# A change to a kernel

A Trainium2 kernel in Tile. Each change is traced through the code before it is run; then its result is given, and at the end why.

## The kernel

This version passes the check below.

~~~python
from contextlib import ExitStack
import concourse.bass as bass
import concourse.tile as tile
from concourse import mybir
from concourse.masks import make_identity, make_upper_triangular
from concourse._compat import with_exitstack
F32 = mybir.dt.float32
AF = mybir.ActivationFunctionType
ALU = mybir.AluOpType
AX = mybir.AxisListType
PSUM = bass.MemoryType.PSUM
P = 128
D = 512
KC = D // P
H = 16
DK = 64
DV = 128
M = 64
HG = 4
NG = H // HG
NQ = 4
FF = 2048
NFB = FF // P
NPB = NFB // 2
NSET = NFB // 4
HD = D // 2
TQ = 2 * P
EPS = 1e-5
CLAMP = 32.0
@with_exitstack
def gated_slot_attention_ffn_kernel(
    ctx: ExitStack,
    tc: tile.TileContext,
    x: bass.AP,
    wq: bass.AP,
    wk: bass.AP,
    wv: bass.AP,
    wg: bass.AP,
    ws: bass.AP,
    wo: bass.AP,
    gnw: bass.AP,
    w1: bass.AP,
    w2: bass.AP,
    w3: bass.AP,
    had: bass.AP,
    out: bass.AP,
):
    nc = tc.nc
    B, T, _ = x.shape
    NCB = T // P
    NCH = B * NCB
    of = out.rearrange("b t d -> (b t) d")
    NBLK = NCB // 4
    const = ctx.enter_context(tc.tile_pool(name="const", bufs=1))
    small = ctx.enter_context(tc.tile_pool(name="small", bufs=4))
    ident = const.tile([P, P], F32, name="ident")
    make_identity(nc, ident)
    causal = const.tile([P, P], F32, name="causal")
    make_upper_triangular(nc, causal, val=1.0, diag=True)
    mhalf = const.tile([P, 2 * NQ], F32, name="mhalf")
    nc.gpsimd.memset(mhalf, -0.5)
    gn = const.tile([P, 1], F32, name="gn")
    nc.sync.dma_start(out=gn, in_=gnw.rearrange("(p o) -> p o", o=1))
    causal4 = const.tile([P, NQ, P], F32, name="causal4")
    for i in range(NQ):
        nc.gpsimd.tensor_copy(causal4[:, i, :], causal)
    causal_b = causal4.rearrange("p (o q) t -> p o q t", o=1).to_broadcast([P, 2, NQ, P])
    def row_stats(src):
        st = small.tile([P, 6], F32, name="st")
        nc.vector.bn_stats(st, src)
        mv = small.tile([P, 2], F32, name="mv")
        nc.vector.bn_aggr(mv, st)
        rs = small.tile([P, 1], F32, name="lrs")
        nc.gpsimd.tensor_scalar(rs, mv[:, 1:2], 1.0, EPS, ALU.mult, ALU.add)
        nc.gpsimd.tensor_tensor(rs, rs, mhalf[:, 0:1], ALU.pow)
        return mv[:, 0:1], rs
    def normalize(t, stats):
        nc.vector.tensor_scalar(t, t, *stats, ALU.subtract, ALU.mult)
    LEFT = {1: 0, 2: 1, 3: 6, 4: 2, 5: 3, 6: 4, 7: 5}
    RIGHT = {1: 0, 2: 1, 3: 2, 4: 6, 5: 3, 6: 4, 7: 5}
    SUM = {1: "c1", 6: "c1", 7: "c1", 4: "c1", 5: "c2", 3: "c2", 2: "c3"}
    dram = ctx.enter_context(tc.tile_pool(name="dram", bufs=1, space=bass.MemoryType.DRAM))
    w2s = [dram.tile([P, 7, HD], F32, name=f"w2s{hb}") for hb in range(NPB)]
    w13s = [dram.tile([P, 7, 7, 2, P], F32, name=f"w13s{p}") for p in range(NSET)]
    fxd = [dram.tile([P, 7, 7, 2 * P], F32, name=f"fxd{j}") for j in range(NBLK)]
    yb = dram.tile([P, 7, 2, 2, 2 * P], F32, name="yb")
    yd = [dram.tile([P, D], F32, name=f"yd{n}") for n in range(NCH)]
    with ExitStack() as att:
        wp = att.enter_context(tc.tile_pool(name="wp", bufs=1))
        xp = att.enter_context(tc.tile_pool(name="xp", bufs=2))
        yp = att.enter_context(tc.tile_pool(name="yp", bufs=8))
        wpo = att.enter_context(tc.tile_pool(name="wpo", bufs=1))
        keep = att.enter_context(tc.tile_pool(name="keep", bufs=1))
        c2 = att.enter_context(tc.tile_pool(name="c2", bufs=2))
        c1 = att.enter_context(tc.tile_pool(name="c1", bufs=1))
        hp = att.enter_context(tc.tile_pool(name="hp", bufs=1))
        pps = att.enter_context(tc.tile_pool(name="pps", bufs=1, space=PSUM))
        pch = att.enter_context(tc.tile_pool(name="pch", bufs=1, space=PSUM))
        ps = [pps.tile([P, 2, 512], F32, name=f"ps{i}") for i in range(2)]
        def bank(at, width=P):
            return ps[at // 2][:, at % 2].rearrange("p (i t) -> p i t", t=width)
        def banks(at, width=P):
            return ps[at // 2].rearrange("p b (i t) -> p b i t", t=width)
        def flat(at):
            return ps[at // 2].rearrange("p b (i t) -> p (b i) t", t=P)
        hk = keep.tile([P, NQ, M], F32, name="hk")
        hv = keep.tile([P, NQ, DV], F32, name="hv")
        zc = keep.tile([1, NQ, P], F32, name="zc")
        xd = [dram.tile([P, 7, 2, P], F32, name=f"xd{n}") for n in range(NCB)]
        PAIRS = [(i, j, slice(j * DK, (j + 1) * DK)) for i in range(NQ) for j in range(2)]
        OPENS = (1, 2, 5)
        class Weights:
            def __init__(self, name, parts, raw=None, pool=wp):
                width = sum(p[1] for p in parts)
                self.t = pool.tile([P, 7, 2, width], F32, name=name)
                self.low = c1.tile([P, 2, width], F32, name="low", tag="low")
                self.raw = raw
                at = 0
                for src, n in parts:
                    for (i, j), dst in (
                        ((0, 0), self.t[:, 0]), ((0, 1), self.t[:, 1]), ((1, 1), self.t[:, 2]), ((1, 0), self.low),
                    ):
                        nc.sync.dma_start(
                            out=dst[:, :, at : at + n],
                            in_=src(j)[:, i * n : (i + 1) * n].rearrange("(c p) f -> p c f", p=P),
                        )
                    at += n
            def sums(self, k):
                t, low = self.t, self.low
                if k == 0:
                    if self.raw is not None:
                        self.raw(t[:, 0:3])
                        self.raw(low)
                    nc.vector.tensor_tensor(t[:, 3], low, t[:, 2], ALU.add)
                elif k == 1:
                    nc.vector.tensor_tensor(t[:, 5], t[:, 0], low, ALU.subtract)
                elif k == 2:
                    nc.vector.tensor_tensor(t[:, 4], t[:, 3], t[:, 0], ALU.subtract)
                else:
                    nc.vector.tensor_tensor(t[:, 6], t[:, 1], t[:, 4], ALU.subtract)
        def rows_of(src, g, width):
            return lambda j: src[j * HD : (j + 1) * HD, g * width : (g + 1) * width]
        def load_qks(g):
            return Weights("wqks", [(rows_of(a, g, HG * DK), P) for a in (wq, wk, ws)])
        def load_vg(g):
            return Weights("wvg", [(rows_of(a, g, HG * DV), HD) for a in (wv, wg)])
        def load_o(g):
            def scaled(a):
                nc.gpsimd.tensor_scalar(a, a, gn, 0.5, ALU.mult, ALU.mult)
            at = g * HG * DV
            return Weights("wo_", [(lambda j: wo[at + 2 * j * DV : at + (2 * j + 2) * DV, :], HD)], scaled, wpo)
        def right_factor(dst, tp):
            nc.scalar.copy(dst[:, 0:2].rearrange("p s c t -> p (s c) t"), tp[:, 0:4])
            nc.scalar.copy(dst[:, 2], tp[:, 6:8])
            b12 = tp[:, 4:6]
            nc.vector.tensor_tensor(dst[:, 3], b12, dst[:, 0], ALU.subtract)
            nc.vector.tensor_tensor(dst[:, 5], dst[:, 2], b12, ALU.subtract)
            nc.gpsimd.tensor_tensor(dst[:, 4], dst[:, 2], dst[:, 3], ALU.subtract)
            nc.gpsimd.tensor_tensor(dst[:, 6], dst[:, 1], dst[:, 4], ALU.subtract)
        class Unit:
            def __init__(self, width, multiply):
                self.multiply, self.kept = multiply, {}
                for c in ("c1", "c2", "c3"):
                    t = pch.tile([P, 512], F32, name=c, tag=c, bufs=2 if c == "c1" else 1)
                    setattr(self, c, t[:, 0:width])
            def sum(self, k):
                return getattr(self, SUM[k])
            def product(self, k):
                self.multiply(self.sum(k), k)
            def into(self, t, k):
                s = self.sum(k)
                if k in (1, 5, 6):
                    width = s.shape[1]
                    self.kept[k] = c1.tile([P, 512], F32, name=f"kept{k}")[:, 0:width]
                    nc.scalar.copy(self.kept[k], s)
                elif k == 4:
                    nc.scalar.copy(t[:, 2], s)
                else:
                    to, other = {2: (0, 1), 7: (3, 5), 3: (1, 6)}[k]
                    nc.vector.tensor_tensor(t[:, to], s, self.kept[other], ALU.add)
        class Step:
            def __init__(self, g, n):
                self.g, self.n, self.first, self.final = g, n, n == 0, n == NCB - 1
            def load_x(self):
                self.xb = xp.tile([P, 7, 2, P], F32, name="xb")
                if self.g:
                    nc.sync.dma_start(out=self.xb, in_=xd[self.n])
                    return
                self.xin = []
                for b in range(2):
                    t = yp.tile([P, D], F32, name="xin", tag="rows")
                    nc.sync.dma_start(out=t, in_=x[b, self.n * P : (self.n + 1) * P, :])
                    self.xin.append(t)
            def make_x(self):
                if self.g:
                    return
                tp = flat(0)
                for b in range(2):
                    for c in range(KC):
                        nc.tensor.transpose(tp[:, b * KC + c, :], self.xin[b][:, c * P : (c + 1) * P], ident)
                right_factor(self.xb, tp)
                nc.sync.dma_start(out=xd[self.n], in_=self.xb)
            def q(self, k):
                if k == 1:
                    self.t1 = c1.tile([P, NQ, 3 * P], F32, name="t1")
                    self.uq = Unit(3 * P, self.multiply_q)
                self.uq.product(k)
                self.uq.into(self.t1, k)
            def multiply_q(self, out, k):
                wt = w["qks"].t
                for c in range(2):
                    xk, wk_ = self.xb[:, RIGHT[k], c, :], wt[:, LEFT[k], c, :]
                    for i in range(3):
                        a, b = (wk_[:, i * P : (i + 1) * P], xk) if i < 2 else (xk, wk_[:, 2 * P :])
                        nc.tensor.matmul(
                            out[:, i * P : (i + 1) * P], lhsT=a, rhs=b,
                            start=(k in OPENS and c == 0 and i == 0), stop=(c == 1), skip_group_check=True,
                        )
            def exp_s(self):
                self.e = c2.tile([P, NQ, P], F32, name="e")
                if self.first:
                    self.e2 = self.e
                else:
                    self.e2 = c1.tile([P, NQ, P], F32, name="e2")
                nc.vector.tensor_scalar(self.e2, self.t1[:, :, 2 * P :], -CLAMP, CLAMP, ALU.max, ALU.min)
                nc.scalar.activation(self.e, self.e2, AF.Exp)
                if not self.first:
                    nc.scalar.activation(self.e2, self.e2, AF.Exp)
                    nc.gpsimd.tensor_tensor(self.e2[0:1], self.e2[0:1], zc, ALU.add)
            def v(self, k):
                if k == 1:
                    self.t2 = c2.tile([P, NQ, 512], F32, name="t2")
                    self.uv = Unit(512, self.multiply_v)
                self.uv.product(k)
                if k != 3:
                    self.uv.into(self.t2, k)
            def multiply_v(self, out, k):
                for c in range(2):
                    nc.tensor.matmul(
                        out, lhsT=self.xb[:, RIGHT[k], c, :], rhs=w["vg"].t[:, LEFT[k], c, :],
                        start=(k in OPENS and c == 0), stop=(c == 1), skip_group_check=True,
                    )
            def value(self, i, j):
                return self.t2[:, i, j * DV : (j + 1) * DV]
            def tanh(self):
                self.th = c1.tile([P, NQ, HD], F32, name="th", tag="big")
                nc.scalar.activation(self.th, self.t2[:, :, HD:], AF.Tanh, scale=0.5)
            def silu(self):
                gate = self.t2[:, :, HD:]
                nc.vector.scalar_tensor_tensor(gate, self.th, 1.0, gate, ALU.add, ALU.mult)
            def k_e_transposed(self):
                tp = flat(2)
                for i in range(NQ):
                    nc.tensor.transpose(tp[:, i, :], self.t1[:, i, P : 2 * P], ident)
                for i in range(NQ):
                    nc.tensor.transpose(tp[:, NQ + i, :], self.e[:, i, :], ident)
                self.ke = c1.tile([P, 2 * NQ, P], F32, name="ke")
                nc.scalar.copy(self.ke, tp)
            def running_sum(self):
                nc.tensor.matmul(bank(0), lhsT=causal, rhs=self.e2, start=True, stop=True)
                z = c1.tile([P, NQ, P], F32, name="z")
                nc.scalar.copy(z, bank(0))
                self.z = z
                if not self.final:
                    nc.sync.dma_start(out=zc, in_=z[P - 1 : P])
                self.iz = c1.tile([P, NQ, P], F32, name="iz")
                self.reciprocal(0)
            def reciprocal(self, half):
                h = slice(2 * half, 2 * half + 2)
                nc.vector.reciprocal(self.iz[:, h], self.z[:, h])
            def scores(self):
                aa, pn = banks(2), banks(0, M)
                q, k = self.t1[:, :, 0:P], self.t1[:, :, P : 2 * P]
                for i, j, h in PAIRS:
                    nc.tensor.matmul(aa[:, j, i], lhsT=k[h, i], rhs=q[h, i], start=True, stop=True)
                if not self.first:
                    for i, j, h in PAIRS:
                        nc.tensor.matmul(
                            pn[:, j, i], lhsT=q[h, i], rhs=hk[h, i, :],
                            start=(i == 0), stop=False, skip_group_check=True,
                        )
                self.a1 = c1.tile([P, 2, NQ, P], F32, name="a1", tag="a")
                nc.vector.tensor_tensor(self.a1, aa, causal_b, ALU.mult)
            def slots(self):
                pn = banks(0, M)
                for i, j, _ in PAIRS:
                    for th in (slice(0, DK), slice(DK, P)):
                        nc.tensor.matmul(
                            pn[th, j, i], lhsT=self.a1[:, j, i, th], rhs=self.e[:, i, j * M : (j + 1) * M],
                            start=self.first, stop=True, skip_group_check=True,
                        )
                if not self.final:
                    pk = bank(2, M)
                    for i, j, h in PAIRS:
                        nc.tensor.matmul(
                            pk[h, i], lhsT=self.ke[:, i, h], rhs=self.e[:, i, h], start=True, stop=True,
                        )
                    if self.first:
                        nc.scalar.copy(hk, pk[:, 0:NQ])
                    else:
                        nc.vector.tensor_tensor(hk, hk, pk[:, 0:NQ], ALU.add)
                self.r = r = c1.tile([P, NQ, 2 * M], F32, name="r")
                nc.vector.tensor_tensor(
                    r.rearrange("p q (j m) -> p j q m", j=2), pn[:, :, 0:NQ],
                    self.iz.rearrange("p q (j m) -> p j q m", j=2), ALU.mult,
                )
                self.r8 = r.rearrange("p q (j m) -> p (q j) m", j=2)
                mx = small.tile([P, 2 * NQ], F32, name="mx")
                nc.vector.tensor_reduce(mx, self.r8, AX.X, ALU.max)
                mxb = mx.rearrange("p (h o) -> p h o", o=1).to_broadcast([P, 2 * NQ, M])
                nc.vector.tensor_tensor(self.r8, self.r8, mxb, ALU.subtract)
                nc.scalar.activation(r, r, AF.Exp, scale=DK**-0.5)
            def softmax_sum(self):
                self.sm = small.tile([P, 2 * NQ], F32, name="sm")
                nc.vector.tensor_reduce(self.sm, self.r8, AX.X, ALU.add)
                nc.vector.reciprocal(self.sm, self.sm)
                nc.gpsimd.tensor_tensor(self.r, self.r, self.iz, ALU.mult)
            def softmax_end(self):
                smb = self.sm.rearrange("p (h o) -> p h o", o=1).to_broadcast([P, 2 * NQ, M])
                nc.vector.tensor_tensor(self.r8, self.r8, smb, ALU.mult)
            def r_transposed(self):
                for i in range(NQ):
                    nc.tensor.transpose(bank(0)[:, i, :], self.r[:, i, :], ident)
                self.rT = c1.tile([P, NQ, P], F32, name="rT")
                nc.scalar.copy(self.rT, bank(0))
            def scores2(self):
                aa, po = banks(2), banks(0)
                for i, j, h in PAIRS:
                    nc.tensor.matmul(
                        aa[:, j, i], lhsT=self.ke[h, NQ + i, :], rhs=self.rT[h, i, :], start=True, stop=True,
                    )
                if not self.first:
                    for i, j, h in PAIRS:
                        nc.tensor.matmul(
                            po[:, j, i], lhsT=self.rT[h, i, :], rhs=hv[h, i, :],
                            start=(i == 0), stop=False, skip_group_check=True,
                        )
                self.a2 = c1.tile([P, 2, NQ, P], F32, name="a2", tag="a")
                nc.vector.tensor_tensor(self.a2, aa, causal_b, ALU.mult)
            def values(self):
                po, pv = banks(0), bank(2)
                for i, j, _ in PAIRS:
                    for th in (slice(0, DK), slice(DK, P)):
                        nc.tensor.matmul(
                            po[th, j, i], lhsT=self.a2[:, j, i, th], rhs=self.value(i, j),
                            start=self.first, stop=True, skip_group_check=True,
                        )
                if not self.final:
                    for i, j, h in PAIRS:
                        nc.tensor.matmul(
                            pv[h, i], lhsT=self.e[:, i, h], rhs=self.value(i, j), start=True, stop=True,
                        )
                sq = c1.tile([P, 2, NQ, DV], F32, name="sq", tag="big")
                nc.scalar.activation(sq, po, AF.Square)
                self.gj = self.t2[:, :, HD:].rearrange("p q (j d) -> p j q d", d=DV)
                nc.vector.tensor_tensor(self.gj, po, self.gj, ALU.mult)
                if not self.final:
                    if self.first:
                        nc.scalar.copy(hv, pv)
                    else:
                        nc.vector.tensor_tensor(hv, hv, pv, ALU.add)
                ss = small.tile([P, 2 * NQ], F32, name="ss")
                nc.vector.tensor_reduce(ss, sq.rearrange("p j q d -> p (j q) d"), AX.X, ALU.add)
                nc.gpsimd.tensor_scalar(ss, ss, 1.0 / DV, EPS, ALU.mult, ALU.add)
                nc.gpsimd.tensor_tensor(ss, ss, mhalf, ALU.pow)
                ssb = ss.rearrange("p (j q o) -> p j q o", j=2, o=1).to_broadcast([P, 2, NQ, DV])
                nc.gpsimd.tensor_tensor(self.gj, self.gj, ssb, ALU.mult)
            def load_rows(self):
                self.rows = []
                for b in range(2):
                    t = yp.tile([P, D], F32, name="rows", tag="rows")
                    n = self.n
                    nc.sync.dma_start(out=t, in_=yd[b * NCB + n] if self.g else x[b, n * P : (n + 1) * P, :])
                    self.rows.append(t)
            def o_transposed(self):
                tp = flat(2)
                for b in range(2):
                    for i in range(2):
                        for j in range(2):
                            at = HD + j * DV
                            nc.tensor.transpose(
                                tp[:, b * 4 + i * 2 + j, :], self.t2[:, 2 * i + b, at : at + DV], ident
                            )
                self.ob = c1.tile([P, 7, 2, P], F32, name="ob")
                right_factor(self.ob, tp)
            def o(self, k):
                if k == 1:
                    self.uo = Unit(HD, self.multiply_o)
                self.uo.product(k)
                to = {1: (0, 0), 2: (0, 0), 5: (1, 1), 6: (0, 1), 3: (0, 1), 7: (1, 1), 4: (1, 0)}[k]
                y_ = self.rows[to[1]][:, to[0] * HD : (to[0] + 1) * HD]
                nc.vector.tensor_tensor(y_, self.uo.sum(k), y_, ALU.add)
            def multiply_o(self, out, k):
                for c in range(2):
                    nc.tensor.matmul(
                        out, lhsT=self.ob[:, RIGHT[k], c, :], rhs=w["o"].t[:, LEFT[k], c, :],
                        start=(k in OPENS and c == 0), stop=(c == 1), skip_group_check=True,
                    )
            def row_stats(self):
                if self.g == NG - 1:
                    self.stats = [row_stats(t) for t in self.rows]
            def store_rows(self):
                for b in range(2):
                    if self.g == NG - 1:
                        normalize(self.rows[b], self.stats[b])
                    nc.sync.dma_start(out=yd[b * NCB + self.n], in_=self.rows[b])
        hm = hp.tile([P, P], F32, name="hm")
        nc.sync.dma_start(out=hm, in_=had)
        def load_row(src, at):
            t = yp.tile([P, D], F32, name="raw", tag="rows")
            nc.sync.dma_start(out=t, in_=src[at * P : (at + 1) * P])
            return t
        def first_sums(eng, dst, a11, a12, a21, a22):
            eng.tensor_tensor(dst[:, 0], a21, a22, ALU.add)
            eng.tensor_tensor(dst[:, 2], a11, a21, ALU.subtract)
            eng.tensor_tensor(dst[:, 1], dst[:, 0], a11, ALU.subtract)
            eng.tensor_tensor(dst[:, 3], a12, dst[:, 1], ALU.subtract)
        def second_sums(eng, dst, b11, b12, b21, b22):
            eng.tensor_tensor(dst[0], b12, b11, ALU.subtract)
            eng.tensor_tensor(dst[2], b22, b12, ALU.subtract)
            eng.tensor_tensor(dst[1], b22, dst[0], ALU.subtract)
            eng.tensor_tensor(dst[3], b21, dst[1], ALU.subtract)
        def up_weights():
            todo = [(p, i, half) for p in range(NSET) for i in range(2) for half in range(2)]
            def load(p, i, half):
                return [load_row((w1, w3)[i], p + NSET * (2 * half + q)) for q in range(2)]
            def inner(d, src, at, n):
                t = hp.tile([P, 4, 2, P], F32, name="inner", tag="h3", bufs=4)[:, :, 0:n]
                first_sums(nc.vector, t, *(src(r, c) for r in range(2) for c in range(2)))
                o = d[:, at : at + n].rearrange("p m k t -> p k m t")
                for c in range(2):
                    nc.sync.dma_start(out=o[:, c], in_=src(0, c))
                nc.sync.dma_start(out=o[:, 2], in_=src(1, 1))
                for k in range(4):
                    nc.sync.dma_start(out=o[:, 3 + k], in_=t[:, k])
            def inners(d, wt, outer):
                inner(d, lambda r, c: wt[:, 0, r, :, c], 0, 2)
                yield
                inner(d, lambda r, c: wt[:, 1, r, 1:2, c], 2, 1)
                yield
                inner(d, lambda r, c: outer[:, 0:2, r, c], 3, 2)
                yield
                inner(d, lambda r, c: outer[:, 2:4, r, c], 5, 2)
            raws, rest = load(*todo[0]), iter(())
            both = hp.tile([P, 2, 2, 2, 2, 2, P], F32, name="both", tag="h1")
            for n, (p, i, half) in enumerate(todo):
                next(rest, None)
                yield
                wt = both[:, n // 2 % 2]
                tp = ps[1].rearrange("p q (c t) -> p q c t", t=P)
                for q in range(2):
                    for c in range(KC):
                        nc.tensor.transpose(tp[:, q, c], raws[q][:, c * P : (c + 1) * P], ident)
                nc.scalar.copy(wt[:, half].rearrange("p i a b t -> p i (a b) t"), tp)
                next(rest, None)
                yield
                next(rest, None)
                if half:
                    outer = hp.tile([P, 4, 2, 2, P], F32, name="outer", tag="h2")
                    first_sums(nc.vector, outer, *(wt[:, r, :, c] for r in range(2) for c in range(2)))
                    rest = inners(w13s[p][:, :, :, i], wt, outer)
                yield
                if n + 1 < len(todo):
                    raws = load(*todo[n + 1])
                yield
            for _ in rest:
                yield
        def down_weights():
            for pair in ((0, 2), (1, 3)):
                wh = hp.tile([P, 2, NFB, P], F32, name="wh", tag="h1")
                t0 = None
                def product(n):
                    nc.tensor.matmul(bank(0), lhsT=hm, rhs=t0, start=True, stop=True)
                    nc.scalar.copy(wh[:, n // 4, n % 4 * 4 : n % 4 * 4 + 4], bank(0))
                def load(n):
                    t = yp.tile([P, D], F32, name="raw", tag="rows")
                    at = n % 4 * D
                    nc.sync.dma_start(out=t, in_=w2[pair[n // 4] * P : (pair[n // 4] + 1) * P, at : at + D])
                    return t
                raw = load(0)
                for n in range(8):
                    if n:
                        product(n - 1)
                    yield
                    for c in range(4):
                        nc.tensor.transpose(bank(2)[:, c, :], raw[:, c * P : (c + 1) * P], ident)
                    t0 = hp.tile([P, 4, P], F32, name="t0", tag="h3", bufs=4)
                    nc.scalar.copy(t0, bank(2))
                    yield
                    yield
                    if n < 7:
                        raw = load(n + 1)
                    yield
                product(7)
                for i in range(2):
                    ping = hp.tile([P, NFB, P], F32, name="ping", tag="h2")
                    for s in range(4):
                        src, dst = (wh[:, i], ping) if s % 2 == 0 else (ping, wh[:, i])
                        a = src.rearrange("p (a two s) d -> p a two s d", two=2, s=1 << s)
                        o = dst.rearrange("p (a two s) d -> p a two s d", two=2, s=1 << s)
                        nc.vector.tensor_tensor(o[:, :, 0], a[:, :, 0], a[:, :, 1], ALU.add)
                        nc.vector.tensor_tensor(o[:, :, 1], a[:, :, 0], a[:, :, 1], ALU.subtract)
                        yield
                j = pair[0] * P
                for hb in range(NPB):
                    b11, b21, b12, b22 = (wh[:, i, hb + h * NPB] for i in range(2) for h in range(2))
                    t = hp.tile([P, 4, P], F32, name="t", tag="h3", bufs=4)
                    nc.vector.tensor_tensor(t[:, 0], b12, b11, ALU.subtract)
                    nc.gpsimd.tensor_tensor(t[:, 2], b22, b12, ALU.subtract)
                    nc.vector.tensor_tensor(t[:, 1], b22, t[:, 0], ALU.subtract)
                    nc.gpsimd.tensor_tensor(t[:, 3], b21, t[:, 1], ALU.subtract)
                    o = w2s[hb][:, :, j : j + P]
                    for at, b in enumerate((b11, b21, b22)):
                        nc.sync.dma_start(out=o[:, at], in_=b)
                    nc.sync.dma_start(out=o[:, 3:7], in_=t)
                    if hb % 2:
                        yield
        def rows_transposed(step):
            n = step.n
            if n % 4 == 0:
                y["T"] = hp.tile([P, KC, 2, 2, TQ], F32, name="yT", tag="h1")
            tp = flat(0)
            for b in range(2):
                for c in range(KC):
                    nc.tensor.transpose(tp[:, b * KC + c, :], step.rows[b][:, c * P : (c + 1) * P], ident)
            at = n % 2 * P
            for b in range(2):
                nc.scalar.copy(y["T"][:, :, b, n % 4 // 2, at : at + P], tp[:, b * KC : (b + 1) * KC])
        def block(j):
            b11, b12, b21, b22 = (y["T"][:, 2 * r : 2 * r + 2, c] for r in range(2) for c in range(2))
            def tile_(name):
                return hp.tile([P, 2, 2, TQ], F32, name=name, tag="h3", bufs=4)
            halves = hp.tile([P, 2, 4, TQ], F32, name="halves", tag="h2")
            made = []
            def inner(m, src):
                t = halves[:, len(made) % 2]
                made.append(m)
                second_sums(nc.vector, [t[:, k] for k in range(4)], *(src[:, r, c] for r in range(2) for c in range(2)))
                o = fxd[j][:, m]
                nc.sync.dma_start(out=o[:, 0:2], in_=src[:, :, 0])
                nc.sync.dma_start(out=o[:, 2], in_=src[:, 1, 1])
                nc.sync.dma_start(out=o[:, 3:7], in_=t)
            t1, t2, t3, t4 = (tile_(f"y{k}") for k in (1, 2, 3, 4))
            second_sums(nc.gpsimd, (t1, t2, t3, t4), b11, b12, b21, b22)
            for m, src in enumerate((b11, b21, b22, t1, t2, t3, t4)):
                if m == 3:
                    yield
                inner(m, src)
                yield
        def work():
            for _ in range(4):
                yield
            yield from up_weights()
            while not y["second"]:
                yield
            yield from down_weights()
        y = {"second": False}
        pieces = [work()]
        steps = [Step(g, n) for g in range(NG) for n in range(NCB)]
        w, nw = {}, {}
        def run(new, now, before, old):
            def do(step, name, *args):
                if step is not None:
                    getattr(step, name)(*args)
            g = now.g if now is not None else NG
            last = now is not None and now.final and g + 1 < NG
            o_last = old is not None and old.final and old.g + 1 < NG
            opens = now is not None and now.first
            o_opens = o_last or now is steps[0]
            if opens:
                w["qks"] = nw.pop("qks")
            do(now, "q", 1)
            do(old, "o", 3)
            if new is not steps[1]:
                do(new, "load_x")
            do(old, "o", 6)
            do(now, "q", 5)
            do(old, "o", 7)
            do(new, "make_x")
            y["second"] = new is not None and new.g > 0
            next(pieces[0], None)
            if opens:
                nw["vg"].sums(0)
            do(now, "q", 2)
            do(old, "o", 4)
            if o_last:
                nw["o"] = load_o(old.g + 1)
            do(old, "row_stats")
            next(pieces[0], None)
            if opens:
                nw["vg"].sums(1)
            do(now, "q", 6)
            if opens:
                nw["vg"].sums(2)
            do(now, "q", 3)
            next(pieces[0], None)
            do(old, "store_rows")
            do(before, "r_transposed")
            do(now, "q", 7)
            do(before, "scores2")
            if opens:
                nw["vg"].sums(3)
            do(now, "q", 4)
            if last:
                nw["qks"] = load_qks(g + 1)
            do(now, "exp_s")
            if opens:
                w["vg"] = nw.pop("vg")
            do(now, "v", 1)
            do(before, "load_rows")
            do(before, "values")
            do(now, "v", 5)
            if o_opens:
                nw["o"].sums(0)
            do(now, "running_sum")
            do(now, "v", 2)
            if o_opens:
                nw["o"].sums(1)
            do(now, "k_e_transposed")
            do(now, "v", 6)
            if last:
                nw["qks"].sums(0)
            do(now, "scores")
            do(now, "reciprocal", 1)
            do(now, "v", 7)
            if o_opens:
                nw["o"].sums(2)
            do(now, "slots")
            do(now, "v", 3)
            if now is not None:
                now.uv.into(now.t2, 3)
            do(now, "softmax_sum")
            do(before, "o_transposed")
            do(now, "softmax_end")
            do(now, "v", 4)
            if last:
                nw["vg"] = load_vg(g + 1)
                nw["qks"].sums(1)
            do(now, "tanh")
            if o_opens:
                nw["o"].sums(3)
            if before is not None and before.first:
                w["o"] = nw.pop("o")
            do(before, "o", 1)
            if last:
                nw["qks"].sums(2)
            do(before, "o", 5)
            do(now, "silu")
            do(before, "o", 2)
            if last:
                nw["qks"].sums(3)
            next(pieces[0], None)
            if old is not None and old.g == NG - 1 and old.n < NCB - 4:
                rows_transposed(old)
                if old.n % 4 == 3:
                    pieces[0] = block(old.n // 4)
        with tc.manual_schedule(
            engines={mybir.EngineType.PE, mybir.EngineType.DVE, mybir.EngineType.Activation, mybir.EngineType.Pool}
        ):
            steps[0].load_x()
            nw["qks"] = load_qks(0)
            steps[1].load_x()
            nw["vg"] = load_vg(0)
            nw["o"] = load_o(0)
            steps[0].make_x()
            for k in range(4):
                nw["qks"].sums(k)
            N = len(steps)
            for i in range(N + 2):
                run(*(steps[j] if 0 <= j < N else None for j in (i + 1, i, i - 1, i - 2)))
            for _ in pieces[0]:
                pass
    xp = ctx.enter_context(tc.tile_pool(name="fxb", bufs=1, reuse_waits="tile"))
    wp = ctx.enter_context(tc.tile_pool(name="fw13", bufs=2, reuse_waits="tile"))
    ap_ = ctx.enter_context(tc.tile_pool(name="facc", bufs=4, reuse_waits="tile"))
    hp = ctx.enter_context(tc.tile_pool(name="fhid", bufs=2, reuse_waits="tile"))
    w2p = ctx.enter_context(tc.tile_pool(name="fw2", bufs=2, reuse_waits="tile"))
    rp = ctx.enter_context(tc.tile_pool(name="fres", bufs=1, reuse_waits="tile"))
    pdn = ctx.enter_context(tc.tile_pool(name="pdn", bufs=1, reuse_waits="tile", space=PSUM))
    pup = ctx.enter_context(tc.tile_pool(name="pup", bufs=1, reuse_waits="tile", space=PSUM))
    NU = NBLK * NSET
    OUTER = (1, 2, 5, 3, 6, 7, 4)
    DELAY = 9
    INNER = (1, 5, 6, 2, 7, 3, 4)
    BLOCK = {1: 0, 2: 0, 5: 3, 7: 3, 6: 1, 3: 1, 4: 2}
    ENDS = (2, 7, 3, 4)
    def sums(pool, width, name):
        return {c: pool.tile([P, width], F32, name=name + c, tag=c, bufs=2 if c == "c1" else 1) for c in ("c1", "c2", "c3")}
    xb = {}
    def load_x(blk, at):
        xb[at] = xp.tile([P, 7, TQ], F32, name=f"xb{at}")
        nc.sync.dma_start(out=xb[at], in_=fxd[blk][:, at])
    def load_w(u, i):
        t = wp.tile([P, 7, 2, P], F32, name="w13")
        nc.sync.dma_start(out=t, in_=w13s[u % NSET][:, LEFT[OUTER[i]]])
        return t
    later = []
    def after(slots, f):
        later.append([slots, f])
    def slot():
        for e in later:
            e[0] -= 1
        for e in [e for e in later if e[0] <= 0]:
            later.remove(e)
            e[1]()
    def silu(h, at, src):
        a21 = h["a21"]
        hid = h["hid"]
        place = {11: hid[:, :, 0], 21: hid[:, :, 1], 22: hid[:, :, 2], 12: a21}[at]
        o = place.rearrange("p i (j t) -> p i j t", j=2)
        v = src.rearrange("p (i j) t -> p i j t", j=2)
        gate, lin = v[:, :, :, 0:TQ], v[:, :, :, TQ:]
        nc.scalar.activation(o, gate, AF.Silu)
        def piece(i):
            nc.gpsimd.tensor_tensor(o[:, i], o[:, i], lin[:, i], ALU.mult)
            if at == 12:
                nc.gpsimd.tensor_tensor(hid[:, i, 5], hid[:, i, 0], a21[:, i], ALU.subtract)
            elif at == 22:
                nc.gpsimd.tensor_tensor(hid[:, i, 3], a21[:, i], hid[:, i, 2], ALU.add)
                nc.gpsimd.tensor_tensor(hid[:, i, 4], hid[:, i, 3], hid[:, i, 0], ALU.subtract)
            elif at == 21:
                nc.gpsimd.tensor_tensor(hid[:, i, 6], hid[:, i, 1], hid[:, i, 4], ALU.subtract)
        for i in range(2):
            after(2 + i, lambda i=i: piece(i))
    def up(u, h):
        blk, p = divmod(u, NSET)
        h["hid"] = hp.tile([P, 2, 7, 2 * TQ], F32, name="hid")
        h["a21"] = hp.tile([P, 2, 2 * TQ], F32, name="a21", bufs=1)
        t = {}
        def add(into, s, b, first=None):
            nc.vector.tensor_tensor(into[:, b], s, (into if first is None else first)[:, b], ALU.add)
        for i, m in enumerate(OUTER):
            w, left, right = ws.pop(0), LEFT, xb[RIGHT[m]]
            if i < 6 or u + 1 < NU:
                ws.append(load_w(u + (i + 1) // 7, (i + 1) % 7))
            to, first = {5: ("v", None), 3: ("w", "v"), 1: ("u", None), 2: ("x", "u")}.get(m, ("u", "u"))
            if to not in t:
                t[to] = ap_.tile([P, 4, 2 * TQ], F32, name="acc_" + to, tag="acc")
            if i == 3:
                h["w2"] = w2p.tile([P, 2, 7, HD], F32, name="w2t")
                for j in range(2):
                    nc.sync.dma_start(out=h["w2"][:, j], in_=w2s[p + j * NSET])
            c = sums(pup, 2 * TQ, "u")
            for k in INNER:
                s = c[SUM[k]]
                for j in range(2):
                    nc.tensor.matmul(
                        s[:, j * TQ : (j + 1) * TQ], lhsT=w[:, LEFT[k], j, :], rhs=right[:, RIGHT[k], :],
                        start=(k in (1, 2, 5) and j == 0), stop=True, skip_group_check=True,
                    )
                b = BLOCK[k]
                if k in (1, 5, 6, 4):
                    if first is None:
                        nc.scalar.copy(t[to][:, b], s)
                    else:
                        add(t[to], s, b, t[first])
                else:
                    add(t[to], s, b)
                if m in (6, 7) and k in ENDS:
                    o = t["w" if m == 6 else "v"][:, b]
                    nc.gpsimd.tensor_tensor(o, o, t["u"][:, b], ALU.add)
                if k == 4:
                    if p == NSET - 1 and blk + 1 < NBLK:
                        load_x(blk + 1, RIGHT[m])
                    if m in (2, 6, 7, 4):
                        at, src = {2: (11, "x"), 6: (12, "w"), 7: (22, "v"), 4: (21, "u")}[m]
                        silu(h, at, t[src])
                yield
    def down(u, h):
        blk, p = divmod(u, NSET)
        for k in range(4):
            if p == 0:
                for i in range(2):
                    r = rp.tile([P, D], F32, name="res", tag=f"res{i}{k}")
                    nc.sync.dma_start(out=r, in_=yd[i * NCB + blk * 4 + k])
                    res[i, k] = r
            c = sums(pdn, HD, "d")
            for m in INNER:
                s = c[SUM[m]]
                for i in range(2):
                    nc.tensor.matmul(
                        s, lhsT=h["hid"][:, i, LEFT[m], k * P : (k + 1) * P], rhs=h["w2"][:, i, RIGHT[m], :],
                        start=(m in (1, 2, 5) and i == 0), stop=(i == 1), skip_group_check=True,
                    )
                i, j = divmod(BLOCK[m], 2)
                r = res[i, k][:, j * HD : (j + 1) * HD]
                nc.vector.tensor_tensor(r, s, r, ALU.add)
                yield
            if p == NSET - 1:
                rows = [(res[i, k], i * NCB + blk * 4 + k) for i in range(2)]
                stats = [row_stats(t) for t, _ in rows]
                def finish(rows=rows, stats=stats):
                    for (t, n), st in zip(rows, stats):
                        normalize(t, st)
                        nc.sync.dma_start(out=of[n * P : (n + 1) * P, :], in_=t)
                after(2, finish)
    def last_block():
        j = NBLK - 1
        n = KC * 4 * TQ
        room = hp.tile([P, 2, 7, 2 * TQ], F32, name="room", tag="hid").rearrange("p a b c -> p (a b c)")
        yT = room[:, 0:n].rearrange("p (c b j t) -> p c b j t", c=KC, b=2, j=2)
        t1, t2, t4 = (
            room[:, n + i * 4 * TQ : n + (i + 1) * 4 * TQ].rearrange("p (r c t) -> p r c t", r=2, c=2) for i in range(3)
        )
        rows = w2p.tile([P, 2, 7, HD], F32, name="rows", tag="w2t").rearrange("p a b c -> p (a b c)")
        rows = [rows[:, i * D : (i + 1) * D] for i in range(6)]
        todo = [(b, k) for k in range(4) for b in range(2)]
        def load(i):
            b, k = todo[i]
            nc.sync.dma_start(out=rows[i % 6], in_=yd[b * NCB + 4 * j + k])
        for i in range(6):
            load(i)
        yield
        for i, (b, k) in enumerate(todo):
            tp = pdn.tile([P, KC, P], F32, name="tpy", tag=("c2", "c3")[i % 2])
            for c in range(KC):
                nc.tensor.transpose(tp[:, c, :], rows[i % 6][:, c * P : (c + 1) * P], ident)
            nc.scalar.copy(yT[:, :, b, k // 2, k % 2 * P : k % 2 * P + P], tp)
            if i + 6 < len(todo):
                load(i + 6)
            yield
        b11, b12, b21, b22 = (yT[:, 2 * r : 2 * r + 2, c] for r in range(2) for c in range(2))
        def store(m, src):
            nc.sync.dma_start(out=yb[:, m], in_=src)
        store(0, b11)
        store(1, b21)
        store(2, b22)
        for m, dst, a, b in ((3, t1, b12, b11), (4, t2, b22, t1), (6, t4, b21, t2), (5, t1, b22, b12)):
            nc.gpsimd.tensor_tensor(dst, a, b, ALU.subtract)
            store(m, dst)
            yield
        for m in range(7):
            t = rp.tile([P, 2, 2, TQ], F32, name="inner")
            nc.sync.dma_start(out=t, in_=yb[:, m])
            o = fxd[j][:, m]
            nc.sync.dma_start(out=o[:, 0:2], in_=yb[:, m, :, 0])
            nc.sync.dma_start(out=o[:, 2], in_=yb[:, m, 1, 1])
            c11, c12, c21, c22 = (t[:, r, c] for r in range(2) for c in range(2))
            yield
            yield
            for k, dst, a, b in ((3, c11, c12, c11), (5, c12, c22, c12), (4, c22, c22, c11), (6, c21, c21, c22)):
                nc.vector.tensor_tensor(dst, a, b, ALU.subtract)
                nc.sync.dma_start(out=o[:, k], in_=dst)
                yield
    res = {}
    with tc.manual_schedule(
        engines={mybir.EngineType.PE, mybir.EngineType.DVE, mybir.EngineType.Activation, mybir.EngineType.Pool}
    ):
        for at in (RIGHT[m] for m in OUTER):
            load_x(0, at)
        ws = [load_w(0, 0)]
        last, queue, done = last_block(), [], 0
        next(last)
        def next_down():
            while queue:
                if next(queue[0], 0) is None:
                    return
                queue.pop(0)
        for u in range(NU):
            h = {}
            ups = up(u, h)
            for n in range(49):
                next(ups)
                slot()
                if n % (6 if u else 2) == 1 and n < (49 if u else 26):
                    next(last, None)
                while done < ((u - 1) * 49 + n + 1 - DELAY) * 4 // 7:
                    next_down()
                    done += 1
                    slot()
            for _ in ups:
                pass
            queue.append(down(u, h))
        while done < NU * 28:
            if done == (NU - 1) * 28:
                while later:
                    slot()
            next_down()
            done += 1
            slot()
        next_down()
        while later:
            slot()
_INS = [
    "L0_attn_hidden_states", "L0_attn_Wq", "L0_attn_Wk", "L0_attn_Wv", "L0_attn_Wg",
    "L0_attn_Ws", "L0_attn_Wo", "L0_attn_g_norm_weight", "L0_ffn_W1", "L0_ffn_W2", "L0_ffn_W3",
]
def _hadamard(np):
    i = np.arange(P)
    ones = np.zeros((P, P), np.int64)
    for k in range(7):
        ones += ((i[:, None] >> k) & 1) & ((i[None, :] >> k) & 1)
    scale = np.float32(1 / np.sqrt(FF))
    return np.where(ones % 2 == 0, scale, -scale).astype(np.float32)
def kernel(**inputs):
    import numpy as np
    import concourse.bacc as bacc
    from concourse.bass_utils import run_bass_kernel_spmd
    nc = bacc.Bacc("TRN2", target_bir_lowering=False, num_devices=1)
    arrays, args = {}, []
    def given(name, a):
        a = np.ascontiguousarray(a)
        arrays[name] = a
        args.append(nc.dram_tensor(name, a.shape, mybir.dt.from_np(a.dtype), kind="ExternalInput").ap())
    for name in _INS:
        given(f"in_{name}", inputs[name])
    given("hadamard", _hadamard(np))
    shape = np.shape(inputs["L0_attn_hidden_states"])
    args.append(nc.dram_tensor("out_0", shape, F32, kind="ExternalOutput").ap())
    with tile.TileContext(nc) as tc:
        gated_slot_attention_ffn_kernel(tc, *args)
    r = run_bass_kernel_spmd(nc, [arrays], core_ids=[0])
    return r.results[0]["out_0"]
~~~

## The check

Each version is built for the chip and then run in the instruction-level simulator with its race detector on. The run must end, and the outputs must be finite and agree with the reference within bounds. A version can fail by a data race, a semaphore race, a deadlock, NaN or inf, wrong values, a read of memory that it has not written, or a refusal by the build. The simulator fills memory that was never written with NaN and refuses most reads of bytes that still belong to an earlier tile. Tile gives a tile its slot at its first write; tiles of one tag take their slots in the order in which the code first writes them, while other ready work may be reordered; a deadlock over slots is found when the kernel is built. The race detector takes semaphore waits and drains, with what follows from them, as order. Queue order serves between TensorE's matmuls and transposes, except in the row-tile case below; on another engine it does not order a compute instruction's write after an earlier compute instruction's read, whatever the distance. It also counts as data races, when nothing orders them, two engines on one PSUM bank and 32-partition quadrant, reads included; two matmuls from different row tiles of one tiling mode into one bank and quadrant; and two Pool instructions in which different Q7 cores both read or both write the same 16 partitions, the cores being counted from each operand's start partition. A wait on an engine's compute instruction covers its earlier compute instructions. Most reads of SBUF or PSUM bytes last written under another tensor's name are refused, padding included.

## Change 1, to the kernel above

~~~diff
--- before.py
+++ after.py
@@ -83,7 +83,8 @@
     w2s = [dram.tile([P, 7, HD], F32, name=f"w2s{hb}") for hb in range(NPB)]
     w13s = [dram.tile([P, 7, 7, 2, P], F32, name=f"w13s{p}") for p in range(NSET)]
     fxd = [dram.tile([P, 7, 7, 2 * P], F32, name=f"fxd{j}") for j in range(NBLK)]
-    yb = dram.tile([P, 7, 2, 2, 2 * P], F32, name="yb")
+    yb = {(j, r, b): dram.tile([P, 2, 2, 2 * P], F32, name=f"yb{j}{r}{b}") for j in range(NBLK - 1) for r in range(2) for b in range(2)}
+    yl = dram.tile([P, 7, 2, 2, 2 * P], F32, name="yl")
     yd = [dram.tile([P, D], F32, name=f"yd{n}") for n in range(NCH)]
     with ExitStack() as att:
         wp = att.enter_context(tc.tile_pool(name="wp", bufs=1))
@@ -517,19 +518,23 @@
                         yield
         def rows_transposed(step):
             n = step.n
-            if n % 4 == 0:
-                y["T"] = hp.tile([P, KC, 2, 2, TQ], F32, name="yT", tag="h1")
             tp = flat(0)
             for b in range(2):
                 for c in range(KC):
                     nc.tensor.transpose(tp[:, b * KC + c, :], step.rows[b][:, c * P : (c + 1) * P], ident)
+            t = hp.tile([P, 2, KC, P], F32, name="yT", tag="h1")
+            nc.scalar.copy(t.rearrange("p b c t -> p (b c) t"), tp)
             at = n % 2 * P
             for b in range(2):
-                nc.scalar.copy(y["T"][:, :, b, n % 4 // 2, at : at + P], tp[:, b * KC : (b + 1) * KC])
+                for r in range(2):
+                    nc.sync.dma_start(
+                        out=yb[n // 4, r, b][:, :, n % 4 // 2, at : at + P], in_=t[:, b, 2 * r : 2 * r + 2]
+                    )
         def block(j):
-            b11, b12, b21, b22 = (y["T"][:, 2 * r : 2 * r + 2, c] for r in range(2) for c in range(2))
-            def tile_(name):
-                return hp.tile([P, 2, 2, TQ], F32, name=name, tag="h3", bufs=4)
+            def load(r, c):
+                t = hp.tile([P, 2, 2, TQ], F32, name="yq", tag="h3", bufs=4)
+                nc.sync.dma_start(out=t, in_=yb[j, r, c])
+                return t
             halves = hp.tile([P, 2, 4, TQ], F32, name="halves", tag="h2")
             made = []
             def inner(m, src):
@@ -540,13 +545,29 @@
                 nc.sync.dma_start(out=o[:, 0:2], in_=src[:, :, 0])
                 nc.sync.dma_start(out=o[:, 2], in_=src[:, 1, 1])
                 nc.sync.dma_start(out=o[:, 3:7], in_=t)
-            t1, t2, t3, t4 = (tile_(f"y{k}") for k in (1, 2, 3, 4))
-            second_sums(nc.gpsimd, (t1, t2, t3, t4), b11, b12, b21, b22)
-            for m, src in enumerate((b11, b21, b22, t1, t2, t3, t4)):
-                if m == 3:
+            def outer(o, a, b):
+                for c in range(2):
+                    nc.vector.tensor_tensor(o[:, c], a[:, c], b[:, c], ALU.subtract)
                     yield
-                inner(m, src)
-                yield
+            b11, b12, b22, b21 = load(0, 0), load(0, 1), load(1, 1), load(1, 0)
+            yield
+            inner(0, b11)
+            yield
+            yield from outer(b11, b12, b11)
+            inner(3, b11)
+            yield
+            yield from outer(b12, b22, b12)
+            inner(5, b12)
+            yield
+            inner(2, b22)
+            yield
+            yield from outer(b22, b22, b11)
+            inner(4, b22)
+            yield
+            inner(1, b21)
+            yield
+            yield from outer(b21, b21, b22)
+            inner(6, b21)
         def work():
             for _ in range(4):
                 yield
@@ -610,12 +631,8 @@
             do(before, "load_rows")
             do(before, "values")
             do(now, "v", 5)
-            if o_opens:
-                nw["o"].sums(0)
             do(now, "running_sum")
             do(now, "v", 2)
-            if o_opens:
-                nw["o"].sums(1)
             do(now, "k_e_transposed")
             do(now, "v", 6)
             if last:
@@ -623,13 +640,14 @@
             do(now, "scores")
             do(now, "reciprocal", 1)
             do(now, "v", 7)
-            if o_opens:
-                nw["o"].sums(2)
             do(now, "slots")
             do(now, "v", 3)
             if now is not None:
                 now.uv.into(now.t2, 3)
             do(now, "softmax_sum")
+            if o_opens:
+                nw["o"].sums(0)
+                nw["o"].sums(1)
             do(before, "o_transposed")
             do(now, "softmax_end")
             do(now, "v", 4)
@@ -638,6 +656,7 @@
                 nw["qks"].sums(1)
             do(now, "tanh")
             if o_opens:
+                nw["o"].sums(2)
                 nw["o"].sums(3)
             if before is not None and before.first:
                 w["o"] = nw.pop("o")
@@ -821,7 +840,7 @@
             yield
         b11, b12, b21, b22 = (yT[:, 2 * r : 2 * r + 2, c] for r in range(2) for c in range(2))
         def store(m, src):
-            nc.sync.dma_start(out=yb[:, m], in_=src)
+            nc.sync.dma_start(out=yl[:, m], in_=src)
         store(0, b11)
         store(1, b21)
         store(2, b22)
@@ -831,10 +850,10 @@
             yield
         for m in range(7):
             t = rp.tile([P, 2, 2, TQ], F32, name="inner")
-            nc.sync.dma_start(out=t, in_=yb[:, m])
+            nc.sync.dma_start(out=t, in_=yl[:, m])
             o = fxd[j][:, m]
-            nc.sync.dma_start(out=o[:, 0:2], in_=yb[:, m, :, 0])
-            nc.sync.dma_start(out=o[:, 2], in_=yb[:, m, 1, 1])
+            nc.sync.dma_start(out=o[:, 0:2], in_=yl[:, m, :, 0])
+            nc.sync.dma_start(out=o[:, 2], in_=yl[:, m, 1, 1])
             c11, c12, c21, c22 = (t[:, r, c] for r in range(2) for c in range(2))
             yield
             yield
~~~

### Trace

1. Diff hunks in order.
 - DRAM: `yb` becomes a dict of tiles `[P,2,2,2P]` keyed (j, r, b) for j < NBLK-1. The old array is renamed `yl`.
 - `rows_transposed`: the `yT` tile (tag h1) is now `[P,2,KC,P]` per step, filled by one ACT copy from `flat(0)`, with four DMAs to `yb[n // 4, r, b]`.
 - `block`: four h3 tiles are loaded from `yb`. The outer differences move from Pool to DVE and run in place; the `inner` order and the yields change.
 - `run`: `nw["o"].sums(0..2)` move later.
 - `last_block`: three places use `yl` in place of `yb`.

2. Names. `y["T"]` was used in `rows_transposed` and `block` only, and both uses are gone; `y["second"]` stays. Old `yb` uses were `store`, the `inner` load and the two `o` DMAs, and all four reads or writes now say `yl`. The remaining `yb` uses carry a three-part key. Each DRAM tile has its own name (`yb000`, `yb001`, ...), as `w2s` and `fxd` do, so no two of them share a tag in the bufs=1 pool. Closed.

3. Key range. `rows_transposed` runs for `old.n < NCB - 4`, so n // 4 ≤ NBLK-2 with NCB = 4·NBLK. The dict holds j = 0..NBLK-2. `block(old.n // 4)` uses the same range. No KeyError.

4. Is every byte of `yb[j, r, b]` written before it is read? For j=0: n=0 writes `[:, :, 0, 0:128]`, n=1 `[:, :, 0, 128:256]`, n=2 `[:, :, 1, 0:128]`, n=3 `[:, :, 1, 128:256]`. That is the full `[2,2,256]`. `pieces[0] = block(0)` follows the n=3 call, so the loads come after all four writes in program order, and the dependence goes through tracked DRAM tiles, as with `fxd` and `w13s`. The Trainium skill says that a DMA reading what an earlier one wrote needs that one's completion semaphore; the tracked tile supplies the wait.

5. Layout. `tp[:, b * KC + c]` holds batch b, column chunk c. `t.rearrange("p b c t -> p (b c) t")` keeps that order, so `t[:, b, 2*r : 2*r+2]` is `[P,2,P]`, chunks 2r and 2r+1 of batch b. The destination `[:, :, n % 4 // 2, at : at + P]` is also `[P,2,P]`. The old quadrant was `y["T"][:, 2r:2r+2, c]`, with dims (chunk in half, n pair, t), and c the batch. `load(r, c)` reads `yb[j, r, c]` with the same dims, so b11=(0,0), b12=(0,1), b22=(1,1), b21=(1,0). They match the old unpacking. The partition stays dim 0 in all these patterns.

6. PSUM read. `nc.scalar.copy(..., tp)` reads `[P,8,128]` over the two banks of ps[0]; `k_e_transposed` has the same form with ps[1]. ps[0] is one persistent tile, so the copy waits for the eight transposes and later PE writes wait for the copy. ScalarE may read PSUM at fp32. Closed.

7. Tag h1, one slot. Its size is set by `both` (4096 floats); the new yT needs 1024. The n=1 copy waits for the n=0 DMAs. Can those DMAs wait on anything behind the n=1 ACT copy? They need only the n=0 copy and fresh DRAM tiles, so no cycle. `wh` from `down_weights` shared h1 with yT before, and yT's first write is still at n=0, at the end of the same run. Could n=1..3 hit a still-live `wh`? That needs the size of the generator: about 4 + 64 + a few `rest` yields, a wait for the second pass, then 2·(32+8+4) = 88, near 160. With NCB=16, (3·16+3)·4 = 204 nexts have gone by at the end of the run for n=0. The input size is not printed, but with NCB=8 only 120 would have passed when `block(0)` replaces the generator at n=3, leaving `w2s` incomplete. The passing version therefore has a larger T. If NCB=12, 156 nexts pass by n=0, close to the end, but the first yT write sits where the older one did. The h1 order is not made worse at n=0.

8. Arithmetic in `block`. Old outer sums: t1=b12-b11 (m=3), t3=b22-b12 (m=5), t2=b22-t1 (m=4), t4=b21-t2 (m=6). New:
 - `inner(0, b11)` with raw b11; then b11 := b12-b11 = t1, `inner(3)`.
 - b12 := b22-b12 = t3, where b12 is still raw and b22 raw; `inner(5)`.
 - `inner(2, b22)` raw; b22 := b22-t1 = t2, `inner(4)`.
 - `inner(1, b21)` raw; b21 := b21-t2 = t4, `inner(6)`.
 All seven slots of `fxd[j]` get the right matrix.

9. In-place overwrites. `inner(0, b11)` issues DMAs reading b11, then DVE writes b11. Queue order on DVE would not cover that, nor the earlier DVE reads of b11. These are tracked tile accesses, so waits on the DMAs and on the DVE reads are generated; `manual_schedule` fixes order, not semaphores. Within one `tensor_tensor` the output equals an input at identical addresses, and that op uses no split-port mode, which the Trainium skill ties to single-source ops. Both SBUF inputs start at partition 0. Closed.

10. How many pieces fit before the generator is replaced? Yields: load 1; inner(0) 2; outer 3, 4; inner(3) 5; outer 6, 7; inner(5) 8; inner(2) 9; outer 10, 11; inner(4) 12; inner(1) 13; outer 14, 15; then `inner(6)` runs on the 16th `next`. Between `block(0)` at the end of n=3 and `block(1)` at the end of n=7 there are runs n=4,5,6,7, each with four `next(pieces[0], None)` calls: after `make_x`, after `row_stats`, after `q 3`, and at the end before `rows_transposed`. That is exactly 16, so `inner(6)` is emitted for each block. Zero slack, yet complete. The last block also gets `for _ in pieces[0]: pass`.

11. Tags h3 and h2. Four yq tiles of 1024 floats fit four h3 slots (`inner` of `up_weights` is 1024 too). The next block's loads come after step 10's last access in program order, so the slots come free without needing later work. `halves` (2048 floats, two halves) alternates on `len(made) % 2`: calls 1..7 use 0,1,0,1,0,1,0. Each reuse waits for the earlier DMA. Closed.

12. `sums` for o. Order stays 0, 1, 2, 3, and all precede `w["o"] = nw.pop("o")` and `do(before, "o", 1)`. Do the later reads of `low` (tag low, one slot) meet a newer low tile? In run 0 the order is qks, vg, o, and the next low is `load_qks` in a `last` run. In an `o_last` run, now.n=1, so the previous low (vg) finished at now.n=0 and the next comes at now.final, many runs on. No blocked DMA is needed by these sums.

13. Cross-engine wait of the moved sums. Pool order: the `softmax_sum` multiply, then `scaled` twice, then `right_factor`. DVE `sums(0)` waits for `scaled`; Pool's multiply waits for the ACT exp, earlier DVE work on r, and iz. All of it precedes in every queue, and no edge runs backwards. `sums(2)` and `sums(3)` read t3, t0, t1, t4, already made.

14. `yl` in `last_block` keeps the shape and the stores/loads of the old `yb`. SBUF does not grow: h1, h2 and h3 maxima are unchanged.

15. Weighing. No fault was found in indices, coverage, slots or order. The riskiest access is `inner(6, b21)` on the sixteenth `next`; the four `next(pieces[0], None)` per run over four runs close it exactly. Next comes the in-place rewriting of yq tiles under outstanding DMAs, closed by tile tracking. The forecast is a pass.

Verdict before the run: it passes the check (chance of passing: 90 in 100).

### Result

The version passed the check.

## Why change 1 passed

A near version deadlocked:

~~~text
DeadlockException: Deadlock detected!
Tile xb_16572 (needed by I-16573, InstDMACopy from kernel.py::187) is waiting for a slot of tag 'xb' (without tag= or offset=, a tile's tag is its name) of pool 'xp' (bufs=2); all of that tag's slots are held by xb_15970, xb_16274.
Tile yT_16248 (needed by I-16257, InstTensorCopy from kernel.py::528) is waiting for a slot of tag 'h1' of pool 'hp' (bufs=1); all of that tag's slots are held by yT_15062.
[cut]
~~~

From that version to this one (the hunks that bear on the fault; 2 others are left out):

~~~diff
--- before.py
+++ after.py
@@ -84,5 +84,6 @@
     w13s = [dram.tile([P, 7, 7, 2, P], F32, name=f"w13s{p}") for p in range(NSET)]
     fxd = [dram.tile([P, 7, 7, 2 * P], F32, name=f"fxd{j}") for j in range(NBLK)]
-    yb = dram.tile([P, 7, 2, 2, 2 * P], F32, name="yb")
+    yb = {(j, r, b): dram.tile([P, 2, 2, 2 * P], F32, name=f"yb{j}{r}{b}") for j in range(NBLK - 1) for r in range(2) for b in range(2)}
+    yl = dram.tile([P, 7, 2, 2, 2 * P], F32, name="yl")
     yd = [dram.tile([P, D], F32, name=f"yd{n}") for n in range(NCH)]
     with ExitStack() as att:
@@ -518,17 +519,21 @@
         def rows_transposed(step):
             n = step.n
-            if n % 4 == 0:
-                y["T"] = hp.tile([P, KC, 2, 2, TQ], F32, name="yT", tag="h1")
             tp = flat(0)
             for b in range(2):
                 for c in range(KC):
                     nc.tensor.transpose(tp[:, b * KC + c, :], step.rows[b][:, c * P : (c + 1) * P], ident)
+            t = hp.tile([P, 2, KC, P], F32, name="yT", tag="h1")
+            nc.scalar.copy(t.rearrange("p b c t -> p (b c) t"), tp)
             at = n % 2 * P
             for b in range(2):
-                nc.scalar.copy(y["T"][:, :, b, n % 4 // 2, at : at + P], tp[:, b * KC : (b + 1) * KC])
+                for r in range(2):
+                    nc.sync.dma_start(
+                        out=yb[n // 4, r, b][:, :, n % 4 // 2, at : at + P], in_=t[:, b, 2 * r : 2 * r + 2]
+                    )
         def block(j):
-            b11, b12, b21, b22 = (y["T"][:, 2 * r : 2 * r + 2, c] for r in range(2) for c in range(2))
-            def tile_(name):
-                return hp.tile([P, 2, 2, TQ], F32, name=name, tag="h3", bufs=4)
+            def load(r, c):
+                t = hp.tile([P, 2, 2, TQ], F32, name="yq", tag="h3", bufs=4)
+                nc.sync.dma_start(out=t, in_=yb[j, r, c])
+                return t
             halves = hp.tile([P, 2, 4, TQ], F32, name="halves", tag="h2")
             made = []
@@ -541,12 +546,27 @@
                 nc.sync.dma_start(out=o[:, 2], in_=src[:, 1, 1])
                 nc.sync.dma_start(out=o[:, 3:7], in_=t)
-            t1, t2, t3, t4 = (tile_(f"y{k}") for k in (1, 2, 3, 4))
-            for o, a, b in ((t1, b12, b11), (t3, b22, b12), (t2, b22, t1), (t4, b21, t2)):
+            def outer(o, a, b):
                 for c in range(2):
                     nc.vector.tensor_tensor(o[:, c], a[:, c], b[:, c], ALU.subtract)
                     yield
-            for m, src in enumerate((b11, b21, b22, t1, t2, t3, t4)):
-                inner(m, src)
-                yield
+            b11, b12, b22, b21 = load(0, 0), load(0, 1), load(1, 1), load(1, 0)
+            yield
+            inner(0, b11)
+            yield
+            yield from outer(b11, b12, b11)
+            inner(3, b11)
+            yield
+            yield from outer(b12, b22, b12)
+            inner(5, b12)
+            yield
+            inner(2, b22)
+            yield
+            yield from outer(b22, b22, b11)
+            inner(4, b22)
+            yield
+            inner(1, b21)
+            yield
+            yield from outer(b21, b21, b22)
+            inner(6, b21)
         def work():
             for _ in range(4):
~~~

The likeliest break was the one `h1` slot.

In the near version `y["T"]` was a long-lived tile. `block` read it over many `next` calls: eight in the sums loop, then the first three of the seven for `inner` (m = 0, 1, 2). Each run gives four calls, so the old `yT` had seen only the t1 and t3 sums when `rows_transposed` at the next `n % 4 == 0` wrote a new one. That copy waits for a slot whose release needs later reads: `b22` for t2, `b21` for t4, and `b11`, `b21` and `b22` in `inner`. DVE reads among them stand behind the next run's `q` 2 sum, which waits for `kept[1]`, and its ACT copy stands behind the `yT` copy in ACT's fixed order, which is a cycle. The message shows it: `yT_16248`, needed by InstTensorCopy I-16257, waits for `h1` held by `yT_15062`. The `xb` line is likely a consequence.

The kernel before the change was protected because `second_sums` and `inner` for m = 0, 1, 2 all finished within four calls.

Here `t = hp.tile([P, 2, KC, P], F32, name="yT", tag="h1")` is read only by the four DMAs issued in the same function. `block` reads `yb` through `h3` tiles, whose last access comes on the sixteenth call, before the next block's loads. The rule, from the code and the message: a tile's last reader must be written before a one-slot tag's next first writer when the order on that writer's engine is fixed and the reader waits for work behind the writer.

On a chip. No chip run of this version is shown, and a pass in the simulator leaves that open.

The trace in hindsight. The forecast was right. Step 7 decided it: it asked whether the `n=1` copy's wait on the `n=0` DMAs could lead back behind that copy, and found no cycle. Step 11 did the same for `h3`. Step 10's sixteen calls against four per run over four runs recount correctly, and so does step 7's total near 160 (4 + 64 + 3 + 88 = 159 yields). One count is false, without effect on the verdict: step 1 says three places use `yl` in place of `yb`, but the diff changes four lines of `last_block`, as step 2 says.

The last step ranked `inner(6, b21)` and the in-place writes highest. It did not say that `yT`'s shorter life is what makes spreading the block's work over sixteen calls safe. The run settles the doubts on the in-place rewriting, on the moved `sums`, and on the unprinted sequence length for the tested shape.

To carry over. When work that reads a one-slot tile is spread over generator steps under a fixed schedule, count the steps before the tag's next first write and check that every reader of the old tile is issued by then, or that the data has moved to storage with its own lifetime.
